# Category-conditioned causal attention, reaction-diffusion update and top-two expert mixing

A Trainium2 kernel in raw Bass, and a series of changes to it. Each change is traced through the code, then its result is given.

The kernel takes eight batch elements as four pairs, and each engine runs its own instruction stream, ordered against the others only by counting semaphores. A prologue loads the weights, builds masks and projections, and carries the first pair through attention and the reaction-diffusion update. A runtime `Fori` of three trips then interleaves sixteen expert slots of pair `f` (eight experts, two hidden halves each) with the attention and diffusion of pair `f + 1`, and an epilogue runs the last pair's experts. The tensor engine writes eight PSUM banks that the scalar and vector engines empty, GPSIMD masks keys and sums feature neighbours, and the sync engine stores `result` once per pair. Most waits carry a threshold computed from the pair and slot index, so that a buffer is rewritten only after the count of its earlier reads has been reached.

## The kernel

This version passes the check below.

~~~python
import concourse.bass as bass
from concourse import mybir
from contextlib import ExitStack
def adaln_attention_reaction_moe(
    nc: bass.Bass,
    x: bass.AP,
    category: bass.AP,
    coef_x: bass.AP,
    coef_y: bass.AP,
    coef_r: bass.AP,
    cond_w: bass.AP,
    cond_b: bass.AP,
    wq: bass.AP,
    bq: bass.AP,
    wk: bass.AP,
    bk: bass.AP,
    wv: bass.AP,
    bv: bass.AP,
    wo: bass.AP,
    bo: bass.AP,
    wq_lsr: bass.AP,
    wk_lsr: bass.AP,
    w_gate: bass.AP,
    w1: bass.AP,
    w2: bass.AP,
    w3: bass.AP,
    out: bass.AP,
):
    F32 = mybir.dt.float32
    F32R = mybir.dt.float32r
    BF16 = mybir.dt.bfloat16
    I32 = mybir.dt.int32
    U32 = mybir.dt.uint32
    ALU = mybir.AluOpType
    ACT = mybir.ActivationFunctionType
    AX = mybir.AxisListType.X
    B, T, D = x.shape
    CATS = cond_w.shape[0]
    H, DH, RANK = wq_lsr.shape
    E, _, HID = w1.shape
    PAIRS = B // 2
    HALF = B // 2
    QR = 4
    QC = H // QR
    SLOTS = 2 * E
    GROUPS = 2 * QR
    SCALE = float(RANK) ** -0.5
    MASKED = -1e30
    assert D == T == H * DH == 128 and HID == 256 and B == 8 and QC == 4
    ctx = ExitStack()
    with ctx:
        def sb(name, shape, dt=F32):
            return ctx.enter_context(nc.sbuf_tensor(name, shape, dt))
        def pb(name):
            return ctx.enter_context(nc.psum_tensor(name, [128, 512], F32))
        def sem(name):
            return ctx.enter_context(nc.semaphore(name))
        x_nat = sb("x_nat", [T, B, D])
        cond_w_sb = sb("cond_w_sb", [D, B, D])
        cond_b_sb = sb("cond_b_sb", [CATS, D])
        proj_w = sb("proj_w", [128, 3, D])
        wk_nat = sb("wk_nat", [128, D])
        lsr_nat = sb("lsr_nat", [128, 2, RANK])
        cols_in = sb("cols_in", [128, 3])
        bo_rows = sb("bo_rows", [T, D])
        cat_row = sb("cat_row", [1, B], I32)
        cat_i = sb("cat_i", [CATS, B], I32)
        coef_rows = sb("coef_rows", [T, 3, B])
        w_gate_sb = sb("w_gate_sb", [D, E])
        w12_nat = sb("w12_nat", [D, 2, E, HID])
        w3_sb = sb("w3_sb", [128, E, 2, D])
        ident = sb("ident", [128, 128])
        ident_b = sb("ident_b", [128, 128], BF16)
        causal_b = sb("causal_b", [T, QC, T], BF16)
        head_rows = sb("head_rows", [128, H])
        stencil = sb("stencil", [T, T])
        part_i = sb("part_i", [CATS, 1], I32)
        part_f = sb("part_f", [CATS, 1])
        expert_i = sb("expert_i", [T, E], I32)
        expert_f = sb("expert_f", [T, E])
        proj_wT = sb("proj_wT", [D, 3, 128])
        lsrT = sb("lsrT", [RANK, 2, 128])
        fold = sb("fold", [128, 128])
        wkT = sb("wkT", [D, 128])
        bk_fold = sb("bk_fold", [128, 1])
        cat_f = sb("cat_f", [CATS, B])
        onehot = sb("onehot", [CATS, B])
        cond_bias = sb("cond_bias", [D, B])
        w12_hi = sb("w12_hi", [D, 2, E, HID], F32R)
        w12_lo = sb("w12_lo", [D, 2, E, HID], F32R)
        coef = sb("coef", [T, PAIRS, 4, 2])
        xT = sb("xT", [D, B, T])
        hT = sb("hT", [D, B, T])
        qk_all = sb("qk_all", [128, PAIRS, 2, 2 * T])
        v_all = sb("v_all", [T, PAIRS, 2, D])
        xbo_all = sb("xbo_all", [T, PAIRS, 2, D])
        qk = sb("qk", [128, 2, 2, T])
        k_head = sb("k_head", [128, 2, QR, QC, T])
        v_pad = sb("v_pad", [T, 2 * QC, 160])
        coef_p = sb("coef_p", [T, 4, 2])
        neg_max = sb("neg_max", [T, 2, QC])
        probs = sb("probs", [T, 2, QC, T])
        row_sum = sb("row_sum", [T, 2, QC, QR])
        inv_sum = sb("inv_sum", [T, 2 * H])
        probsT = sb("probsT", [T, 2, QC, T])
        yT_raw = sb("yT_raw", [128, 2, T])
        y_nat = sb("y_nat", [T, 2, D])
        yT = sb("yT", [128, 2, T])
        x1 = sb("x1", [T, 2, D + 2])
        side_sum = sb("side_sum", [T, 2, D])
        react = sb("react", [T, 2, D])
        react_x = sb("react_x", [T, 2, D])
        du_part = sb("du_part", [T, 2, D])
        du = sb("du", [T, 2, D])
        duT = sb("duT", [D, 2, T])
        duT_hi = sb("duT_hi", [D, 2 * T], F32R)
        duT_lo = sb("duT_lo", [D, 2 * T], F32R)
        logits = sb("logits", [T, 2, E])
        top8 = sb("top8", [T, 2, 8])
        top_i = sb("top_i", [T, 2, 8], U32)
        top_f = sb("top_f", [T, 2, 2])
        gap = sb("gap", [T, 2])
        gap_t = sb("gap_t", [T, 2])
        gate2 = sb("gate2", [T, 2, 2])
        pick = sb("pick", [T, 2, 2, E])
        gates = sb("gates", [T, 2, E])
        tanh_u = sb("tanh_u", [128, 2, 2 * T])
        silu_u = sb("silu_u", [128, 2, 2 * T])
        hidden = sb("hidden", [128, 2, 2, T])
        acc = sb("acc", [T, 2, D])
        result = sb("result", [T, 2, D])
        ps_uv = [pb("ps_uv0"), pb("ps_uv1")]
        ps_s = [pb("ps_s0"), pb("ps_s1")]
        ps_t = pb("ps_t")
        ps_y = [pb("ps_y0"), pb("ps_y1")]
        ps_m = pb("ps_m")
        in_x = [sem("in_x0"), sem("in_x1")]
        in_cat = sem("in_cat")
        in_cond_w = [sem(f"in_cond_w{b}") for b in range(B)]
        in_cond_b = sem("in_cond_b")
        in_proj = sem("in_proj")
        in_wk = sem("in_wk")
        in_lsr = sem("in_lsr")
        in_cols = sem("in_cols")
        in_rows = sem("in_rows")
        in_coef = sem("in_coef")
        in_gate = sem("in_gate")
        in_w12 = [sem("in_w1"), sem("in_w2")]
        in_w3 = sem("in_w3")
        c_id = sem("c_id")
        c_causal = sem("c_causal")
        c_heads = sem("c_heads")
        c_stencil = sem("c_stencil")
        c_iota = sem("c_iota")
        c_zero = sem("c_zero")
        proj_tr = sem("proj_tr")
        proj_cp = sem("proj_cp")
        lsr_tr = sem("lsr_tr")
        lsr_cp = sem("lsr_cp")
        fold_mm = sem("fold_mm")
        fold_cp = sem("fold_cp")
        wk_mm = sem("wk_mm")
        wk_cp = sem("wk_cp")
        cast_done = sem("cast_done")
        onehot_done = sem("onehot_done")
        cb_mm = sem("cb_mm")
        cb_cp = sem("cb_cp")
        coef_done = sem("coef_done")
        hi_done = sem("hi_done")
        lo_done = sem("lo_done")
        xbo_done = sem("xbo_done")
        xT_mm = sem("xT_mm")
        xT_cp = sem("xT_cp")
        hT_mm = sem("hT_mm")
        hT_cp = sem("hT_cp")
        q_mm = sem("q_mm")
        q_cp = sem("q_cp")
        k_mm = sem("k_mm")
        k_cp = sem("k_cp")
        v_mm = sem("v_mm")
        v_cp = sem("v_cp")
        qk_staged = sem("qk_staged")
        v_staged = sem("v_staged")
        k_masked = sem("k_masked")
        s_done = sem("s_done")
        max_done = sem("max_done")
        exp_done = sem("exp_done")
        pT_done = sem("pT_done")
        pT_cp = sem("pT_cp")
        av_done = sem("av_done")
        yraw_cp = sem("yraw_cp")
        inv_done = sem("inv_done")
        ytr_done = sem("ytr_done")
        ynorm_done = sem("ynorm_done")
        yT_mm = sem("yT_mm")
        yT_cp = sem("yT_cp")
        o_done = sem("o_done")
        x1_done = sem("x1_done")
        x1_edges = sem("x1_edges")
        lap_done = sem("lap_done")
        side_done = sem("side_done")
        coef_staged = sem("coef_staged")
        react_done = sem("react_done")
        rx_done = sem("rx_done")
        dup_done = sem("dup_done")
        du_done = sem("du_done")
        duT_mm = sem("duT_mm")
        duT_cp = sem("duT_cp")
        duh_cp = sem("duh_cp")
        dul_cp = sem("dul_cp")
        lg_mm = sem("lg_mm")
        top_done = sem("top_done")
        index_done = sem("index_done")
        index_f = sem("index_f")
        gate2_done = sem("gate2_done")
        picked = sem("picked")
        gates_done = sem("gates_done")
        gap_done = sem("gap_done")
        gap_tanh = sem("gap_tanh")
        uv_done = sem("uv_done")
        tanh_done = sem("tanh_done")
        silu_done = sem("silu_done")
        hid_done = sem("hid_done")
        y_done = sem("y_done")
        acc_done = sem("acc_done")
        out_done = sem("out_done")
        block = ctx.enter_context(nc.Block())
        @block.sync
        def _(sp):
            sp.dma_start(cat_row[:, :], category.rearrange("(a b) -> a b", a=1)).then_inc(in_cat, 16)
            sp.dma_start(x_nat[:, 0:HALF, :], x[0:HALF].rearrange("b t d -> t b d")).then_inc(in_x[0], 16)
            sp.wait_ge(in_cat, 16)
            for b in range(B):
                cat = sp.value_load(cat_row[0:1, b:b + 1], min_val=0, max_val=CATS - 1)
                sp.dma_start(cond_w_sb[:, b, :], cond_w[bass.ds(cat, 1), :, :].rearrange("a d h -> (a d) h"))\
                  .then_inc(in_cond_w[b], 16)
            sp.dma_start(x_nat[:, HALF:B, :], x[HALF:B].rearrange("b t d -> t b d")).then_inc(in_x[1], 16)
            for i, w in enumerate((w1, w2)):
                sp.dma_start(w12_nat[:, i, :, :], w.rearrange("e d h -> d e h")).then_inc(in_w12[i], 16)
            sp.dma_start(w3_sb[:, :, :, :], w3.rearrange("e (c h) d -> h e c d", c=2)).then_inc(in_w3, 16)
            with sp.Fori(0, PAIRS) as f:
                sp.wait_ge(acc_done, E * f + E)
                sp.dma_start(out[bass.ds(2 * f, 2)].rearrange("b t d -> t b d"), result[:, :, :])\
                  .then_inc(out_done, 16)
            sp.wait_ge(out_done, 16 * PAIRS)
        @block.gpsimd
        def _(pool):
            pool.memset(ident[:, :], 0.0).then_inc(c_id, 1)
            pool.memset(causal_b[:, :, :], 0.0).then_inc(c_causal, 1)
            pool.memset(head_rows[:, :], 1.0).then_inc(c_heads, 1)
            pool.memset(stencil[:, :], 0.0).then_inc(c_stencil, 1)
            pool.iota(part_i[:, :], pattern=[[0, 1]], base=0, channel_multiplier=1).then_inc(c_iota, 1)
            pool.iota(expert_i[:, :], pattern=[[1, E]], base=0, channel_multiplier=0).then_inc(c_iota, 1)
            pool.wait_ge(c_id, 1)
            pool.affine_select(out=ident[:, :], in_=ident[:, :], compare_op=ALU.not_equal, fill=1.0,
                               base=0, pattern=[[-1, 128]], channel_multiplier=1).then_inc(c_id, 1)
            pool.wait_ge(c_heads, 1)
            pool.affine_select(out=head_rows[:, :], in_=head_rows[:, :], compare_op=ALU.is_ge, fill=0.0,
                               base=0, pattern=[[-DH, H]], channel_multiplier=1).then_inc(c_heads, 1)
            pool.wait_ge(c_heads, 2)
            pool.affine_select(out=head_rows[:, :], in_=head_rows[:, :], compare_op=ALU.is_ge, fill=0.0,
                               base=DH - 1, pattern=[[DH, H]], channel_multiplier=-1).then_inc(c_heads, 1)
            pool.wait_ge(c_causal, 1)
            pool.affine_select(out=causal_b[:, :, :], in_=causal_b[:, :, :], compare_op=ALU.is_ge, fill=MASKED,
                               base=0, pattern=[[0, QC], [-1, T]], channel_multiplier=1).then_inc(c_causal, 1)
            for n, (first, size, base, value) in enumerate(
                    [(0, T, 0, -2.0), (0, T, 1, 1.0), (0, T, -1, 1.0), (0, 1, -1, 2.0), (T - 1, 1, 2 - T, 2.0)]):
                pool.wait_ge(c_stencil, n + 1)
                cells = stencil[:, first:first + size]
                pool.affine_select(out=cells, in_=cells, compare_op=ALU.not_equal, fill=value,
                                   base=base, pattern=[[-1, size]], channel_multiplier=1).then_inc(c_stencil, 1)
            def mask_keys(rows):
                for r in rows:
                    for c in range(QC):
                        last = pool.tensor_scalar(k_head[:, :, r, c, :], qk[:, 1, :, :],
                                                  head_rows[:, QR * c + r:QR * c + r + 1], 1.0, ALU.mult, ALU.mult)
                    last.then_inc(k_masked, 1)
            def sides(p):
                pool.wait_ge(x1_edges, p + 1)
                pool.tensor_tensor(side_sum[:, :, :], x1[:, :, 0:D], x1[:, :, 2:D + 2], ALU.add)\
                    .then_inc(side_done, 1)
            pool.wait_ge(c_heads, 3)
            pool.wait_ge(qk_staged, 1)
            mask_keys(range(QR))
            pool.wait_ge(in_rows, 16)
            for half in range(2):
                pool.wait_ge(in_x[half], 16)
                for b in range(HALF * half, HALF * half + HALF):
                    last = pool.tensor_tensor(xbo_all[:, b // 2, b % 2, :], x_nat[:, b, :], bo_rows[:, :], ALU.add)
                last.then_inc(xbo_done, 1)
            for q in range(QC):
                pool.wait_ge(hi_done, q + 1)
                pool.tensor_tensor(w12_lo[:, 1, 2 * q:2 * q + 2, :], w12_nat[:, 1, 2 * q:2 * q + 2, :],
                                   w12_hi[:, 1, 2 * q:2 * q + 2, :].bitcast(F32), ALU.subtract).then_inc(lo_done, 1)
            sides(0)
            pool.wait_ge(qk_staged, 2)
            mask_keys(range(QR))
            with pool.Fori(0, PAIRS - 1) as f:
                sides(f + 1)
                mask_keys(range(QR))
        @block.scalar
        def _(act):
            for i, w in enumerate((wq, wv, wo)):
                act.dma_start(proj_w[:, i, :], w).then_inc(in_proj, 16)
            for i, w in enumerate((wq_lsr, wk_lsr)):
                act.dma_start(lsr_nat[:, i, :], w.rearrange("h d r -> (h d) r")).then_inc(in_lsr, 16)
            act.dma_start(wk_nat[:, :], wk).then_inc(in_wk, 16)
            act.dma_start(cat_i[:, :], category.rearrange("(a b) -> a b", a=1).to_broadcast([CATS, B]))\
               .then_inc(in_cond_b, 16)
            act.dma_start(cond_b_sb[:, :], cond_b).then_inc(in_cond_b, 16)
            for i, v in enumerate((bq, bk, bv)):
                act.dma_start(cols_in[:, i:i + 1], v.rearrange("(p a) -> p a", a=1)).then_inc(in_cols, 16)
            act.dma_start(bo_rows[:, :], bo.rearrange("(a d) -> a d", a=1).to_broadcast([T, D])).then_inc(in_rows, 16)
            for i, v in enumerate((coef_x, coef_y, coef_r)):
                act.dma_start(coef_rows[:, i, :], v.rearrange("(a b) -> a b", a=1).to_broadcast([T, B]))\
                   .then_inc(in_coef, 16)
            act.dma_start(w_gate_sb[:, :], w_gate).then_inc(in_gate, 16)
            def exps(p, g):
                G = GROUPS * p + g
                act.wait_ge(max_done, G + 1)
                if g >= 2 or not isinstance(p, int):
                    act.wait_ge(pT_done, G - 1)
                for c in range(QC):
                    last = nc.scalar.activation(probs[:, g % 2, c, :], ps_s[g % 2][:, T * c:T * c + T], ACT.Exp,
                                                bias=neg_max[:, g % 2, c:c + 1],
                                                accum_out=row_sum[:, g // QR, c, g % QR:g % QR + 1])
                last.then_inc(exp_done, 1)
            def copy_probsT(p, g):
                G = GROUPS * p + g
                act.wait_ge(pT_done, G + 1)
                if g >= 2 or not isinstance(p, int):
                    act.wait_ge(av_done, G - 1)
                nc.scalar.activation(probsT[:, g % 2, :, :], ps_t[:, :].rearrange("j (c i) -> j c i", c=QC), ACT.Copy)\
                    .then_inc(pT_cp, 1)
            def copy_yT(p):
                act.wait_ge(yT_mm, p + 1)
                nc.scalar.activation(yT[:, :, :], ps_m[:, 0:2 * T].rearrange("h (b i) -> h b i", b=2), ACT.Identity,
                                     bias=cols_in[:, 2:3]).then_inc(yT_cp, 1)
            def reaction(p):
                act.wait_ge(x1_done, p + 1)
                act.wait_ge(coef_staged, p + 1)
                for b in range(2):
                    last = nc.scalar.activation(react[:, b, :], x1[:, b, 1:D + 1], ACT.Identity,
                                                scale=coef_p[:, 2, b:b + 1], bias=coef_p[:, 3, b:b + 1])
                last.then_inc(react_done, 1)
            def copy_duT(p):
                act.wait_ge(duT_mm, p + 1)
                nc.scalar.activation(duT[:, :, :], ps_m[:, 0:2 * T].rearrange("d (b s) -> d b s", b=2), ACT.Copy)\
                    .then_inc(duT_cp, 1)
            def tanh_slot(f, s):
                act.wait_ge(uv_done, SLOTS * f + s + 1)
                nc.scalar.activation(tanh_u[:, s % 2, :], ps_uv[s % 2][:, 0:2 * T], ACT.Tanh, scale=0.5)\
                    .then_inc(tanh_done, 1)
            def tanh_gap(f):
                act.wait_ge(gap_done, f + 1)
                nc.scalar.activation(gap_t[:, :], gap[:, :], ACT.Tanh, scale=0.5).then_inc(gap_tanh, 1)
            def copy_xT(half):
                act.wait_ge(xT_mm, half + 1)
                nc.scalar.activation(xT[:, HALF * half:HALF * half + HALF, :],
                                     ps_uv[0][:, :].rearrange("d (b t) -> d b t", b=HALF), ACT.Copy).then_inc(xT_cp, 1)
            def copy_q(half):
                act.wait_ge(q_mm, half + 1)
                nc.scalar.activation(qk_all[:, 2 * half:2 * half + 2, 0, :],
                                     ps_y[0][:, :].rearrange("h (p t) -> h p t", p=2), ACT.Identity,
                                     bias=cols_in[:, 0:1]).then_inc(q_cp, 1)
            def copy_v(half):
                act.wait_ge(v_mm, half + 1)
                nc.scalar.activation(v_all[:, 2 * half:2 * half + 2, :, :],
                                     ps_uv[0][:, :].rearrange("t (p b h) -> t p b h", p=2, b=2), ACT.Copy)\
                    .then_inc(v_cp, 1)
            def round_w12(q):
                if q == 0:
                    act.wait_ge(in_w12[0], 16)
                    act.wait_ge(in_w12[1], 16)
                nc.scalar.activation(w12_hi[:, :, 2 * q:2 * q + 2, :], w12_nat[:, :, 2 * q:2 * q + 2, :], ACT.Copy)\
                    .then_inc(hi_done, 1)
            act.wait_ge(lsr_tr, 1)
            nc.scalar.activation(lsrT[:, :, :], ps_s[1][0:RANK, 0:256].rearrange("r (i h) -> r i h", i=2), ACT.Copy)\
                .then_inc(lsr_cp, 1)
            copy_xT(0)
            act.wait_ge(in_cols, 48)
            copy_q(0)
            copy_v(0)
            fill = {0: [lambda: copy_xT(1)], 2: [lambda: copy_q(1)], 3: [lambda: copy_v(1), lambda: round_w12(0)],
                    4: [lambda: round_w12(1)], 5: [lambda: round_w12(2)], 6: [lambda: round_w12(3)]}
            for g in range(GROUPS + 1):
                if g < GROUPS:
                    exps(0, g)
                if g >= 1:
                    copy_probsT(0, g - 1)
                for step in fill.get(g, []):
                    step()
            copy_yT(0)
            reaction(0)
            copy_duT(0)
            with act.Fori(0, PAIRS - 1) as f:
                for s in range(SLOTS):
                    tanh_slot(f, s)
                    if s < GROUPS:
                        exps(f + 1, s)
                    if 1 <= s <= GROUPS:
                        copy_probsT(f + 1, s - 1)
                    if s == 0:
                        tanh_gap(f)
                    if s == 11:
                        copy_yT(f + 1)
                    if s == 12:
                        reaction(f + 1)
                    if s == 14:
                        copy_duT(f + 1)
            for s in range(SLOTS):
                tanh_slot(PAIRS - 1, s)
                if s == 0:
                    tanh_gap(PAIRS - 1)
        @block.vector
        def _(dve):
            def row_max(p, g):
                dve.wait_ge(s_done, GROUPS * p + g + 1)
                nc.vector.tensor_reduce(neg_max[:, g % 2, :], ps_s[g % 2][:, :].rearrange("i (c j) -> i c j", c=QC),
                                        AX, ALU.max, negate=True).then_inc(max_done, 1)
            def stage_pair(p, gone):
                dve.wait_ge(s_done, GROUPS * gone)
                nc.vector.tensor_copy(qk[:, :, :, :], qk_all[:, bass.ds(p, 1), :, :]
                                      .rearrange("h p i (b t) -> h (p i) b t", b=2)).then_inc(qk_staged, 1)
                dve.wait_ge(av_done, GROUPS * gone)
                nc.vector.tensor_copy(
                    v_pad[:, :, :].rearrange("j n (r x) -> j n r x", r=QR)[:, :, :, 0:DH],
                    v_all[:, bass.ds(p, 1), :, :].rearrange("j p b (c r d) -> j (p b c) r d", c=QC, r=QR))\
                    .then_inc(v_staged, 1)
            def copy_yraw(p, b):
                dve.wait_ge(av_done, GROUPS * p + QR * (b + 1))
                nc.vector.tensor_copy(yT_raw[:, b, :], ps_m[:, T * b:T * b + T]).then_inc(yraw_cp, 1)
            def invert_sums(p):
                dve.wait_ge(exp_done, GROUPS * (p + 1))
                nc.vector.reciprocal(inv_sum[:, :], row_sum[:, :, :, :].rearrange("i b c r -> i (b c r)"))\
                    .then_inc(inv_done, 1)
            def norm_y(p):
                dve.wait_ge(ytr_done, p + 1)
                dve.wait_ge(inv_done, p + 1)
                nc.vector.tensor_tensor(
                    y_nat[:, :, :].rearrange("i b (h d) -> i (b h) d", h=H),
                    ps_m[:, 0:2 * D].rearrange("i (n d) -> i n d", d=DH),
                    inv_sum[:, :].rearrange("i (n a) -> i n a", a=1).to_broadcast([T, 2 * H, DH]),
                    ALU.mult).then_inc(ynorm_done, 1)
            def first_residual(p):
                dve.wait_ge(o_done, p + 1)
                nc.vector.tensor_tensor(x1[:, :, 1:D + 1], ps_m[:, 0:2 * D].rearrange("t (b d) -> t b d", b=2),
                                        xbo_all[:, bass.ds(p, 1), :, :].rearrange("t p b d -> t (p b) d"),
                                        ALU.add).then_inc(x1_done, 1)
                dve.wait_ge(react_done, p)
                nc.vector.tensor_copy(coef_p[:, :, :], coef[:, bass.ds(p, 1), :, :]
                                      .rearrange("t p k b -> t (p k) b")).then_inc(coef_staged, 1)
                dve.wait_ge(x1_done, p + 1)
                nc.vector.tensor_copy(x1[:, :, 0:D + 2:D + 1], x1[:, :, 2:D:D - 3]).then_inc(x1_edges, 1)
            def diffuse(p):
                dve.wait_ge(react_done, p + 1)
                nc.vector.tensor_tensor(react_x[:, :, :], react[:, :, :], x1[:, :, 1:D + 1], ALU.mult)\
                    .then_inc(rx_done, 1)
                dve.wait_ge(side_done, p + 1)
                dve.wait_ge(rx_done, p + 1)
                for b in range(2):
                    nc.vector.scalar_tensor_tensor(du_part[:, b, :], side_sum[:, b, :], coef_p[:, 0, b:b + 1],
                                                   react_x[:, b, :], ALU.mult, ALU.add).then_inc(dup_done, 1)
                dve.wait_ge(lap_done, p + 1)
                for b in range(2):
                    dve.wait_ge(dup_done, 2 * p + b + 1)
                    last = nc.vector.scalar_tensor_tensor(du[:, b, :], ps_m[:, D * b:D * b + D],
                                                          coef_p[:, 1, b:b + 1], du_part[:, b, :],
                                                          ALU.mult, ALU.add)
                last.then_inc(du_done, 1)
            def split_duT(p):
                dve.wait_ge(uv_done, SLOTS * p)
                dve.wait_ge(duT_cp, p + 1)
                flat = duT[:, :, :].rearrange("d b t -> d (b t)")
                nc.vector.tensor_copy(duT_hi[:, :], flat).then_inc(duh_cp, 1)
                dve.wait_ge(duh_cp, p + 1)
                nc.vector.tensor_tensor(duT_lo[:, :], flat, duT_hi[:, :].bitcast(F32), ALU.subtract)\
                    .then_inc(dul_cp, 1)
            def rank_experts(f):
                dve.wait_ge(lg_mm, f + 1)
                nc.vector.tensor_copy(logits[:, :, :], ps_m[:, 0:2 * E].rearrange("t (b e) -> t b e", b=2))
                for b in range(2):
                    last = nc.vector.max(top8[:, b, :], ps_m[:, E * b:E * b + E])
                last.then_inc(top_done, 1)
                dve.wait_ge(top_done, f + 1)
                nc.vector.tensor_tensor(gap[:, :].rearrange("t (b a) -> t b a", a=1), top8[:, :, 0:1],
                                        top8[:, :, 1:2], ALU.subtract).then_inc(gap_done, 1)
                for b in range(2):
                    last = nc.vector.max_index(top_i[:, b, :], top8[:, b, :], logits[:, b, :])
                last.then_inc(index_done, 1)
                dve.wait_ge(index_done, f + 1)
                nc.vector.tensor_copy(top_f[:, :, :], top_i[:, :, 0:2]).then_inc(index_f, 1)
            def weigh_experts(f):
                dve.wait_ge(gap_tanh, f + 1)
                for k, sign in enumerate((0.25, -0.25)):
                    nc.vector.tensor_scalar(gate2[:, :, k:k + 1], gap_t[:, :].rearrange("t (b a) -> t b a", a=1),
                                            sign, 0.25, ALU.mult, ALU.add).then_inc(gate2_done, 1)
                dve.wait_ge(index_f, f + 1)
                dve.wait_ge(gate2_done, 2 * f + 2)
                for b in range(2):
                    for k in range(2):
                        nc.vector.tensor_scalar(pick[:, k, b, :], expert_f[:, :], top_f[:, b, k:k + 1],
                                                gate2[:, b, k:k + 1], ALU.is_equal, ALU.mult).then_inc(picked, 1)
                dve.wait_ge(picked, 4 * f + 4)
                nc.vector.tensor_tensor(gates[:, :, :], pick[:, 0, :, :], pick[:, 1, :, :], ALU.add)\
                    .then_inc(gates_done, 1)
            def silu(f, s):
                dve.wait_ge(tanh_done, SLOTS * f + s + 1)
                nc.vector.scalar_tensor_tensor(silu_u[:, s % 2, :], tanh_u[:, s % 2, :], 1.0,
                                               ps_uv[s % 2][:, 0:2 * T], ALU.add, ALU.mult).then_inc(silu_done, 1)
            def gate_hidden(f, s):
                dve.wait_ge(silu_done, SLOTS * f + s + 1)
                nc.vector.tensor_tensor(hidden[:, s % 2, :, :].rearrange("h b t -> h (b t)"), silu_u[:, s % 2, :],
                                        ps_uv[s % 2][:, 2 * T:4 * T], ALU.mult).then_inc(hid_done, 1)
            def add_expert(f, e):
                dve.wait_ge(y_done, SLOTS * f + 2 * e + 2)
                if e == 0:
                    dve.wait_ge(gates_done, f + 1)
                else:
                    dve.wait_ge(acc_done, E * f + e)
                if e == E - 1:
                    dve.wait_ge(out_done, 16 * f)
                for b in range(2):
                    base = x1[:, b, 1:D + 1] if e == 0 else acc[:, b, :]
                    into = result[:, b, :] if e == E - 1 else acc[:, b, :]
                    last = nc.vector.scalar_tensor_tensor(into, ps_y[e % 2][:, D * b:D * b + D],
                                                          gates[:, b, e:e + 1], base, ALU.mult, ALU.add)
                last.then_inc(acc_done, 1)
            def bias_h(half):
                dve.wait_ge(hT_mm, half + 1)
                part = slice(HALF * half, HALF * half + HALF)
                nc.vector.tensor_tensor(hT[:, part, :], ps_uv[1][:, :].rearrange("d (b t) -> d b t", b=HALF),
                                        cond_bias[:, part].rearrange("d (b a) -> d b a", a=1)
                                        .to_broadcast([D, HALF, T]), ALU.add).then_inc(hT_cp, 1)
            def bias_k(half):
                dve.wait_ge(k_mm, half + 1)
                nc.vector.tensor_scalar(qk_all[:, 2 * half:2 * half + 2, 1, :],
                                        ps_y[1][:, :].rearrange("h (p t) -> h p t", p=2), bk_fold[:, 0:1], None,
                                        ALU.add).then_inc(k_cp, 1)
            def w1_rest(q):
                dve.wait_ge(hi_done, q + 1)
                nc.vector.tensor_tensor(w12_lo[:, 0, 2 * q:2 * q + 2, :], w12_nat[:, 0, 2 * q:2 * q + 2, :],
                                        w12_hi[:, 0, 2 * q:2 * q + 2, :].bitcast(F32), ALU.subtract)\
                    .then_inc(lo_done, 1)
            nc.vector.memset(v_pad[:, :, :], 0.0).then_inc(c_zero, 1)
            dve.wait_ge(c_id, 2)
            nc.vector.tensor_copy(ident_b[:, :], ident[:, :]).then_inc(c_id, 1)
            dve.wait_ge(in_cond_b, 32)
            dve.wait_ge(c_iota, 2)
            nc.vector.tensor_copy(cat_f[:, :], cat_i[:, :]).then_inc(cast_done, 1)
            nc.vector.tensor_copy(part_f[:, :], part_i[:, :]).then_inc(cast_done, 1)
            nc.vector.tensor_copy(expert_f[:, :], expert_i[:, :]).then_inc(cast_done, 1)
            dve.wait_ge(cast_done, 3)
            nc.vector.tensor_scalar(onehot[:, :], cat_f[:, :], part_f[:, 0:1], None, ALU.is_equal)\
                .then_inc(onehot_done, 1)
            dve.wait_ge(proj_tr, 1)
            nc.vector.tensor_copy(proj_wT[:, :, :], ps_s[0][:, 0:384].rearrange("d (i h) -> d i h", i=3))\
                .then_inc(proj_cp, 1)
            dve.wait_ge(fold_mm, 1)
            dve.wait_ge(c_heads, 3)
            nc.vector.scalar_tensor_tensor(
                fold[:, :].rearrange("k (h d) -> k h d", h=H), ps_t[:, 0:128].rearrange("k (h d) -> k h d", h=H), SCALE,
                head_rows[:, :].rearrange("k (h a) -> k h a", a=1).to_broadcast([128, H, DH]), ALU.mult, ALU.mult)\
                .then_inc(fold_cp, 1)
            dve.wait_ge(cb_mm, 1)
            nc.vector.tensor_copy(cond_bias[:, :], ps_y[0][:, 0:B]).then_inc(cb_cp, 1)
            dve.wait_ge(cb_cp, 1)
            bias_h(0)
            dve.wait_ge(wk_mm, 1)
            nc.vector.tensor_copy(wkT[:, :], ps_y[1][:, 0:128]).then_inc(wk_cp, 1)
            nc.vector.tensor_copy(bk_fold[:, :], ps_y[1][:, 128:129]).then_inc(wk_cp, 1)
            dve.wait_ge(wk_cp, 2)
            bias_k(0)
            dve.wait_ge(k_cp, 1)
            dve.wait_ge(q_cp, 1)
            dve.wait_ge(v_cp, 1)
            dve.wait_ge(c_zero, 1)
            stage_pair(0, 0)
            dve.wait_ge(in_coef, 48)
            def rows(i):
                return coef_rows[:, i, :].rearrange("t (p b) -> t p b", b=2)
            nc.vector.tensor_copy(coef[:, :, 0, :], rows(0)).then_inc(coef_done, 1)
            nc.vector.tensor_copy(coef[:, :, 1, :], rows(1)).then_inc(coef_done, 1)
            nc.vector.tensor_scalar(coef[:, :, 2, :], rows(2), -1.0, None, ALU.mult).then_inc(coef_done, 1)
            nc.vector.scalar_tensor_tensor(coef[:, :, 3, :], rows(0), -2.0, rows(2), ALU.mult, ALU.add)\
                .then_inc(coef_done, 1)
            fill = {1: [lambda: bias_h(1)], 3: [lambda: bias_k(1), lambda: copy_yraw(0, 0)],
                    4: [lambda: w1_rest(0)], 5: [lambda: w1_rest(1), lambda: copy_yraw(0, 0)],
                    6: [lambda: w1_rest(2)], 7: [lambda: w1_rest(3)]}
            fill[3] = fill[3][:1]
            for g in range(GROUPS):
                row_max(0, g)
                for step in fill.get(g, []):
                    step()
            copy_yraw(0, 1)
            invert_sums(0)
            norm_y(0)
            dve.wait_ge(k_cp, 2)
            dve.wait_ge(q_cp, 2)
            dve.wait_ge(v_cp, 2)
            stage_pair(1, 1)
            dve.wait_ge(xbo_done, 2)
            dve.wait_ge(coef_done, 4)
            first_residual(0)
            diffuse(0)
            split_duT(0)
            with dve.Fori(0, PAIRS - 1) as f:
                for s in range(SLOTS):
                    silu(f, s)
                    if s < GROUPS:
                        row_max(f + 1, s)
                    gate_hidden(f, s)
                    if s == 0:
                        rank_experts(f)
                    if s == 1:
                        weigh_experts(f)
                    if s >= 2 and s % 2 == 0:
                        add_expert(f, s // 2 - 1)
                    if s == 5:
                        copy_yraw(f + 1, 0)
                    if s == 9:
                        copy_yraw(f + 1, 1)
                        invert_sums(f + 1)
                    if s == 10:
                        norm_y(f + 1)
                        stage_pair((f + 2) % PAIRS, f + 2)
                    if s == 12:
                        first_residual(f + 1)
                    if s == 13:
                        diffuse(f + 1)
                    if s == 15:
                        split_duT(f + 1)
                add_expert(f, E - 1)
            for s in range(SLOTS):
                silu(PAIRS - 1, s)
                gate_hidden(PAIRS - 1, s)
                if s == 0:
                    rank_experts(PAIRS - 1)
                if s == 1:
                    weigh_experts(PAIRS - 1)
                if s >= 2 and s % 2 == 0:
                    add_expert(PAIRS - 1, s // 2 - 1)
            add_expert(PAIRS - 1, E - 1)
        @block.tensor
        def _(pe):
            mm = nc.tensor.matmul
            def transpose_x(half):
                pe.wait_ge(in_x[half], 16)
                if half:
                    pe.wait_ge(v_cp, half)
                for b in range(HALF):
                    last = nc.tensor.transpose(ps_uv[0][:, T * b:T * b + T], x_nat[:, HALF * half + b, :], ident[:, :])
                last.then_inc(xT_mm, 1)
            def condition(half):
                pe.wait_ge(xT_cp, half + 1)
                pe.wait_ge(hT_cp, half)
                for b in range(HALF):
                    pe.wait_ge(in_cond_w[HALF * half + b], 16)
                    last = mm(ps_uv[1][:, T * b:T * b + T], cond_w_sb[:, HALF * half + b, :],
                              xT[:, HALF * half + b, :], start=True, stop=True)
                last.then_inc(hT_mm, 1)
            def project_q(half):
                pe.wait_ge(hT_cp, half + 1)
                pe.wait_ge(q_cp, half)
                mm(ps_y[0][:, :], proj_wT[:, 0, :], hT[:, HALF * half:HALF * half + HALF, :],
                   start=True, stop=True).then_inc(q_mm, 1)
            def project_k(half):
                pe.wait_ge(k_cp, half)
                mm(ps_y[1][:, :], wkT[:, :], hT[:, HALF * half:HALF * half + HALF, :],
                   start=True, stop=True).then_inc(k_mm, 1)
            def project_v(half):
                pe.wait_ge(xT_cp, half + 1)
                for b in range(HALF):
                    last = mm(ps_uv[0][:, D * b:D * b + D], hT[:, HALF * half + b, :], proj_wT[:, 1, :],
                              start=True, stop=True)
                last.then_inc(v_mm, 1)
            def scores(p, g):
                G = GROUPS * p + g
                b, r = g // QR, g % QR
                pe.wait_ge(k_masked, QR * p + r + 1)
                if g >= 2 or not isinstance(p, int):
                    pe.wait_ge(exp_done, G - 1)
                mm(ps_s[g % 2][:, :], ident_b[:, :], causal_b[:, :, :], start=True, stop=False)
                mm(ps_s[g % 2][:, :], qk[:, 0, b, :], k_head[:, b, r, :, :], start=False, stop=True)\
                    .then_inc(s_done, 1)
            def transpose_probs(p, g):
                G = GROUPS * p + g
                pe.wait_ge(exp_done, G + 1)
                pe.wait_ge(pT_cp, G)
                for c in range(QC):
                    last = nc.tensor.transpose(ps_t[:, T * c:T * c + T], probs[:, g % 2, c, :], ident[:, :])
                last.then_inc(pT_done, 1)
            def weigh_values(p, g):
                b, r = g // QR, g % QR
                pe.wait_ge(pT_cp, GROUPS * p + g + 1)
                if g == 0:
                    pe.wait_ge(v_staged, p + 1)
                    pe.wait_ge(top_done, p)
                if g == QR:
                    pe.wait_ge(yraw_cp, 2 * p + 1)
                for c in range(QC):
                    last = mm(ps_m[32 * c:32 * c + 32, T * b:T * b + T], v_pad[:, QC * b + c, 32 * r:32 * r + 32],
                              probsT[:, g % 2, c, :], start=r == 0, stop=r == QR - 1)
                last.then_inc(av_done, 1)
            def transpose_y(p):
                pe.wait_ge(yraw_cp, 2 * p + 2)
                for b in range(2):
                    last = nc.tensor.transpose(ps_m[:, D * b:D * b + D], yT_raw[:, b, :], ident[:, :])
                last.then_inc(ytr_done, 1)
            def transpose_y_back(p):
                pe.wait_ge(ynorm_done, p + 1)
                for b in range(2):
                    last = nc.tensor.transpose(ps_m[:, T * b:T * b + T], y_nat[:, b, :], ident[:, :])
                last.then_inc(yT_mm, 1)
            def project_out(p):
                pe.wait_ge(yT_cp, p + 1)
                for b in range(2):
                    last = mm(ps_m[:, D * b:D * b + D], yT[:, b, :], proj_wT[:, 2, :], start=True, stop=True)
                last.then_inc(o_done, 1)
            def laplace_tokens(p):
                pe.wait_ge(x1_done, p + 1)
                mm(ps_m[:, 0:2 * D], stencil[:, :], x1[:, :, 1:D + 1], start=True, stop=True).then_inc(lap_done, 1)
            def transpose_du(p):
                pe.wait_ge(du_done, p + 1)
                for b in range(2):
                    last = nc.tensor.transpose(ps_m[:, T * b:T * b + T], du[:, b, :], ident[:, :])
                last.then_inc(duT_mm, 1)
            def score_experts(p):
                pe.wait_ge(duT_cp, p + 1)
                for b in range(2):
                    last = mm(ps_m[:, E * b:E * b + E], duT[:, b, :], w_gate_sb[:, :], start=True, stop=True)
                last.then_inc(lg_mm, 1)
            def expert_up(f, s):
                e, c = s // 2, s % 2
                if s == 0:
                    pe.wait_ge(dul_cp, f + 1)
                if s >= 2:
                    pe.wait_ge(hid_done, SLOTS * f + s - 1)
                for i in range(2):
                    w_hi = w12_hi[:, i, e, 128 * c:128 * c + 128]
                    w_lo = w12_lo[:, i, e, 128 * c:128 * c + 128]
                    into = ps_uv[s % 2][:, 2 * T * i:2 * T * i + 2 * T]
                    mm(into, w_hi, duT_hi[:, :], start=True, stop=False)
                    mm(into, w_hi, duT_lo[:, :], start=False, stop=False)
                    last = mm(into, w_lo, duT_hi[:, :], start=False, stop=True)
                last.then_inc(uv_done, 1)
            def expert_down(f, s):
                e, c = s // 2, s % 2
                pe.wait_ge(hid_done, SLOTS * f + s + 1)
                if s == 0:
                    pe.wait_ge(acc_done, E * f)
                elif c == 0 and e >= 2:
                    pe.wait_ge(acc_done, E * f + e - 1)
                for b in range(2):
                    last = mm(ps_y[e % 2][:, D * b:D * b + D], hidden[:, s % 2, b, :], w3_sb[:, e, c, :],
                              start=c == 0 and b == 0, stop=c == 1, skip_group_check=True)
                last.then_inc(y_done, 1)
            pe.wait_ge(c_id, 2)
            pe.wait_ge(in_proj, 48)
            for i in range(3):
                last = nc.tensor.transpose(ps_s[0][:, 128 * i:128 * i + 128], proj_w[:, i, :], ident[:, :])
            last.then_inc(proj_tr, 1)
            pe.wait_ge(in_lsr, 32)
            for i in range(2):
                last = nc.tensor.transpose(ps_s[1][0:RANK, 128 * i:128 * i + 128], lsr_nat[:, i, :], ident[:, :])
            last.then_inc(lsr_tr, 1)
            transpose_x(0)
            pe.wait_ge(lsr_cp, 1)
            mm(ps_t[:, 0:128], lsrT[:, 1, :], lsrT[:, 0, :], start=True, stop=True).then_inc(fold_mm, 1)
            pe.wait_ge(onehot_done, 1)
            mm(ps_y[0][:, 0:B], cond_b_sb[:, :], onehot[:, :], start=True, stop=True).then_inc(cb_mm, 1)
            condition(0)
            pe.wait_ge(fold_cp, 1)
            pe.wait_ge(in_wk, 16)
            pe.wait_ge(in_cols, 48)
            mm(ps_y[1][:, 0:128], wk_nat[:, :], fold[:, :], start=True, stop=True)
            mm(ps_y[1][:, 128:129], fold[:, :], cols_in[:, 1:2], start=True, stop=True).then_inc(wk_mm, 1)
            pe.wait_ge(proj_cp, 1)
            pe.wait_ge(cb_cp, 1)
            project_q(0)
            pe.wait_ge(wk_cp, 2)
            project_k(0)
            project_v(0)
            pe.wait_ge(c_id, 3)
            pe.wait_ge(c_causal, 2)
            fill = {0: transpose_x, 1: condition, 2: project_q, 3: lambda half: (project_k(half), project_v(half))}
            for g in range(GROUPS + 2):
                if g < GROUPS:
                    scores(0, g)
                if 1 <= g <= GROUPS:
                    transpose_probs(0, g - 1)
                if g >= 2:
                    weigh_values(0, g - 2)
                if g in fill:
                    fill[g](1)
            transpose_y(0)
            transpose_y_back(0)
            project_out(0)
            pe.wait_ge(c_stencil, 6)
            laplace_tokens(0)
            transpose_du(0)
            pe.wait_ge(in_gate, 16)
            score_experts(0)
            pe.wait_ge(lo_done, 2 * QC)
            pe.wait_ge(in_w3, 16)
            with pe.Fori(0, PAIRS - 1) as f:
                for s in range(SLOTS):
                    expert_up(f, s)
                    if s < GROUPS:
                        scores(f + 1, s)
                    if s == SLOTS - 1:
                        score_experts(f + 1)
                    if s >= 1:
                        expert_down(f, s - 1)
                    if 1 <= s <= GROUPS:
                        transpose_probs(f + 1, s - 1)
                    if 2 <= s <= GROUPS + 1:
                        weigh_values(f + 1, s - 2)
                    if s == 10:
                        transpose_y(f + 1)
                    if s == 11:
                        transpose_y_back(f + 1)
                    if s == 12:
                        project_out(f + 1)
                    if s == 13:
                        laplace_tokens(f + 1)
                    if s == 14:
                        transpose_du(f + 1)
                expert_down(f, SLOTS - 1)
            for s in range(SLOTS):
                expert_up(PAIRS - 1, s)
                if s >= 1:
                    expert_down(PAIRS - 1, s - 1)
            expert_down(PAIRS - 1, SLOTS - 1)
_INS = ["x", "itok_B_0_63", "condB_zX", "condB_zY", "condB_zR", "L0_cond_W", "L0_cond_b", "L0_attn_Wq", "L0_attn_bq",
        "L0_attn_Wk", "L0_attn_bk", "L0_attn_Wv", "L0_attn_bv", "L0_attn_Wo", "L0_attn_bo", "L0_attn_Wq_lsr",
        "L0_attn_Wk_lsr", "L0_ffn_Wg", "L0_ffn_W1", "L0_ffn_W2", "L0_ffn_W3"]
_OUT = ((8, 128, 128), "float32")
def kernel(**inputs):
    import numpy as _np
    import concourse.bacc as _bacc
    from concourse import mybir as _mybir
    from concourse.bass_utils import run_bass_kernel_spmd as _run
    nc = _bacc.Bacc("TRN2", target_bir_lowering=False, num_devices=1)
    arrays, args = {}, []
    for name in _INS:
        a = _np.ascontiguousarray(inputs[name])
        arrays[f"in_{name}_dram"] = a
        args.append(nc.dram_tensor(f"in_{name}_dram", a.shape, _mybir.dt.from_np(a.dtype), kind="ExternalInput").ap())
    shape, dtype = _OUT
    args.append(nc.dram_tensor("out_dram", shape, _mybir.dt.from_np(_np.dtype(dtype)), kind="ExternalOutput").ap())
    adaln_attention_reaction_moe(nc, *args)
    r = _run(nc, [arrays], core_ids=[0])
    return r.results[0]["out_dram"]
~~~

## The check

Each version is built for the chip and then run in the instruction-level simulator with its race detector on. The run must end, and the outputs must be finite and agree with the reference within bounds. A version can fail by a data race (a PSUM bank conflict among them), a semaphore race, a deadlock, NaN or inf, wrong values, a read of memory that it has not written, or a refusal by the build. The simulator fills memory that was never written with NaN and refuses most reads of bytes that still belong to an earlier tile.

## Change 1, to the kernel above

~~~diff
--- before.py
+++ after.py
@@ -242,7 +242,7 @@
                 sp.wait_ge(acc_done, E * f + E)
                 sp.dma_start(out[bass.ds(2 * f, 2)].rearrange("b t d -> t b d"), result[:, :, :])\
                   .then_inc(out_done, 16)
-            sp.wait_ge(out_done, 16 * PAIRS)
+            sp.wait_ge(out_done, 16 * PAIRS + 1)
         @block.gpsimd
         def _(pool):
             pool.memset(ident[:, :], 0.0).then_inc(c_id, 1)
@@ -345,6 +345,8 @@
                 last.then_inc(react_done, 1)
             def copy_duT(p):
                 act.wait_ge(duT_mm, p + 1)
+                if not isinstance(p, int):
+                    act.wait_ge(uv_done, SLOTS * p)
                 nc.scalar.activation(duT[:, :, :], ps_m[:, 0:2 * T].rearrange("d (b s) -> d b s", b=2), ACT.Copy)\
                     .then_inc(duT_cp, 1)
             def tanh_slot(f, s):
@@ -419,10 +421,12 @@
                 nc.vector.tensor_reduce(neg_max[:, g % 2, :], ps_s[g % 2][:, :].rearrange("i (c j) -> i c j", c=QC),
                                         AX, ALU.max, negate=True).then_inc(max_done, 1)
             def stage_pair(p, gone):
-                dve.wait_ge(s_done, GROUPS * gone)
+                if gone is not None:
+                    dve.wait_ge(s_done, GROUPS * gone)
                 nc.vector.tensor_copy(qk[:, :, :, :], qk_all[:, bass.ds(p, 1), :, :]
                                       .rearrange("h p i (b t) -> h (p i) b t", b=2)).then_inc(qk_staged, 1)
-                dve.wait_ge(av_done, GROUPS * gone)
+                if gone is not None:
+                    dve.wait_ge(av_done, GROUPS * gone)
                 nc.vector.tensor_copy(
                     v_pad[:, :, :].rearrange("j n (r x) -> j n r x", r=QR)[:, :, :, 0:DH],
                     v_all[:, bass.ds(p, 1), :, :].rearrange("j p b (c r d) -> j (p b c) r d", c=QC, r=QR))\
@@ -447,7 +451,8 @@
                 nc.vector.tensor_tensor(x1[:, :, 1:D + 1], ps_m[:, 0:2 * D].rearrange("t (b d) -> t b d", b=2),
                                         xbo_all[:, bass.ds(p, 1), :, :].rearrange("t p b d -> t (p b) d"),
                                         ALU.add).then_inc(x1_done, 1)
-                dve.wait_ge(react_done, p)
+                if not isinstance(p, int):
+                    dve.wait_ge(react_done, p)
                 nc.vector.tensor_copy(coef_p[:, :, :], coef[:, bass.ds(p, 1), :, :]
                                       .rearrange("t p k b -> t (p k) b")).then_inc(coef_staged, 1)
                 dve.wait_ge(x1_done, p + 1)
@@ -469,7 +474,8 @@
                                                           ALU.mult, ALU.add)
                 last.then_inc(du_done, 1)
             def split_duT(p):
-                dve.wait_ge(uv_done, SLOTS * p)
+                if not isinstance(p, int):
+                    dve.wait_ge(uv_done, SLOTS * p)
                 dve.wait_ge(duT_cp, p + 1)
                 flat = duT[:, :, :].rearrange("d b t -> d (b t)")
                 nc.vector.tensor_copy(duT_hi[:, :], flat).then_inc(duh_cp, 1)
@@ -519,7 +525,7 @@
                 else:
                     dve.wait_ge(acc_done, E * f + e)
                 if e == E - 1:
-                    dve.wait_ge(out_done, 16 * f)
+                    dve.wait_ge(out_done, 16 * f + 1)
                 for b in range(2):
                     base = x1[:, b, 1:D + 1] if e == 0 else acc[:, b, :]
                     into = result[:, b, :] if e == E - 1 else acc[:, b, :]
@@ -653,7 +659,8 @@
                 last.then_inc(xT_mm, 1)
             def condition(half):
                 pe.wait_ge(xT_cp, half + 1)
-                pe.wait_ge(hT_cp, half)
+                if half:
+                    pe.wait_ge(hT_cp, half)
                 for b in range(HALF):
                     pe.wait_ge(in_cond_w[HALF * half + b], 16)
                     last = mm(ps_uv[1][:, T * b:T * b + T], cond_w_sb[:, HALF * half + b, :],
@@ -661,11 +668,13 @@
                 last.then_inc(hT_mm, 1)
             def project_q(half):
                 pe.wait_ge(hT_cp, half + 1)
-                pe.wait_ge(q_cp, half)
+                if half:
+                    pe.wait_ge(q_cp, half)
                 mm(ps_y[0][:, :], proj_wT[:, 0, :], hT[:, HALF * half:HALF * half + HALF, :],
                    start=True, stop=True).then_inc(q_mm, 1)
             def project_k(half):
-                pe.wait_ge(k_cp, half)
+                if half:
+                    pe.wait_ge(k_cp, half)
                 mm(ps_y[1][:, :], wkT[:, :], hT[:, HALF * half:HALF * half + HALF, :],
                    start=True, stop=True).then_inc(k_mm, 1)
             def project_v(half):
@@ -686,7 +695,8 @@
             def transpose_probs(p, g):
                 G = GROUPS * p + g
                 pe.wait_ge(exp_done, G + 1)
-                pe.wait_ge(pT_cp, G)
+                if g >= 1 or not isinstance(p, int):
+                    pe.wait_ge(pT_cp, G)
                 for c in range(QC):
                     last = nc.tensor.transpose(ps_t[:, T * c:T * c + T], probs[:, g % 2, c, :], ident[:, :])
                 last.then_inc(pT_done, 1)
@@ -695,7 +705,8 @@
                 pe.wait_ge(pT_cp, GROUPS * p + g + 1)
                 if g == 0:
                     pe.wait_ge(v_staged, p + 1)
-                    pe.wait_ge(top_done, p)
+                    if not isinstance(p, int):
+                        pe.wait_ge(top_done, p)
                 if g == QR:
                     pe.wait_ge(yraw_cp, 2 * p + 1)
                 for c in range(QC):
@@ -740,16 +751,12 @@
                     w_hi = w12_hi[:, i, e, 128 * c:128 * c + 128]
                     w_lo = w12_lo[:, i, e, 128 * c:128 * c + 128]
                     into = ps_uv[s % 2][:, 2 * T * i:2 * T * i + 2 * T]
-                    mm(into, w_hi, duT_hi[:, :], start=True, stop=False)
-                    mm(into, w_hi, duT_lo[:, :], start=False, stop=False)
-                    last = mm(into, w_lo, duT_hi[:, :], start=False, stop=True)
+                    last = mm(into, w12_nat[:, i, e, 128 * c:128 * c + 128], duT[:, :, :], start=True, stop=True)
                 last.then_inc(uv_done, 1)
             def expert_down(f, s):
                 e, c = s // 2, s % 2
                 pe.wait_ge(hid_done, SLOTS * f + s + 1)
-                if s == 0:
-                    pe.wait_ge(acc_done, E * f)
-                elif c == 0 and e >= 2:
+                if c == 0 and e >= 2:
                     pe.wait_ge(acc_done, E * f + e - 1)
                 for b in range(2):
                     last = mm(ps_y[e % 2][:, D * b:D * b + D], hidden[:, s % 2, b, :], w3_sb[:, e, c, :],
~~~

The change raises both `out_done` thresholds by one, guards several waits, removes the slot-zero `acc_done` wait in `expert_down`, makes `expert_up` multiply `w12_nat` by `duT`, and adds a `uv_done` wait to `copy_duT`. Two things are to be checked: whether `out_done` can reach `16 * f + 1` before the matching last `add_expert` proceeds, and whether `copy_duT` overwrites `duT` only after `expert_up` has read it.

The only lines that add to `out_done` are the sync engine's stores, 16 per trip. With eight experts, the first store waits for `acc_done` 8. Experts 0 to 6 bring that count to 7, and the eighth comes from `add_expert(0, 7)`. That call now stands behind `dve.wait_ge(out_done, 16 * f + 1)`, which is 1 at f = 0. The store needs the call and the call needs the store, so `out_done` stays 0. The tensor engine enters its next trip and stops at `hid_done` 17 while the count is 16. GPSIMD stops at `x1_edges` 3 while it is 2.

`copy_duT(f + 1)` now waits for `uv_done` 16(f+1), the count of `expert_up(f, 15)`, so it follows the reads of `duT`. That call waits only for `hid_done` 16f+14 and precedes `score_experts(f + 1)`, so no circle arises there.

The final threshold of 65 against four stores' 64 is a second fault, but the sync engine is held in its first trip and never reaches it. With the first pair's last expert held, every stream halts there or in the next trip.

Verdict: it deadlocks.

Result: the version deadlocked.

~~~text
DeadlockException: Deadlock detected!
simulate(): machine quiescent with 27 timeline(s) still parked — deadlock:
  core 0 I-1038: parked on SemWait { wait: SyncWait { sync_type: semaphore, id: 198, ant_name: Some("out_done"), wait_mode: sem_ge_reg, wait_value: None, wait_reg: Some("DVE_tmp_759") }, receive_overhead_ns: 7 }
  core 0 I-1039: parked on DeviceAcquire { device: Engine { engine: DVE, component: WAIT_STAGE }, role: OTHER, parts: DeviceParts { mask: 65535, mode: 0 } }
  core 0 I-1040: parked on DeviceAcquire { device: Engine { engine: DVE, component: WAIT_STAGE }, role: OTHER, parts: DeviceParts { mask: 65535, mode: 0 } }
  core 0 I-1407: parked on DeviceAcquire { device: Engine { engine: PE, component: WAIT_STAGE }, role: OTHER, parts: DeviceParts { mask: 65535, mode: 0 } }
[cut]
~~~

## Change 2, to the kernel above

~~~diff
--- before.py
+++ after.py
@@ -695,7 +695,8 @@
                 pe.wait_ge(pT_cp, GROUPS * p + g + 1)
                 if g == 0:
                     pe.wait_ge(v_staged, p + 1)
-                    pe.wait_ge(top_done, p)
+                    if not isinstance(p, int):
+                        pe.wait_ge(top_done, p)
                 if g == QR:
                     pe.wait_ge(yraw_cp, 2 * p + 1)
                 for c in range(QC):
@@ -747,9 +748,7 @@
             def expert_down(f, s):
                 e, c = s // 2, s % 2
                 pe.wait_ge(hid_done, SLOTS * f + s + 1)
-                if s == 0:
-                    pe.wait_ge(acc_done, E * f)
-                elif c == 0 and e >= 2:
+                if c == 0 and e >= 2:
                     pe.wait_ge(acc_done, E * f + e - 1)
                 for b in range(2):
                     last = mm(ps_y[e % 2][:, D * b:D * b + D], hidden[:, s % 2, b, :], w3_sb[:, e, c, :],
~~~

The change issues the `top_done` wait in `weigh_values` only for loop pairs and removes from `expert_down` the `acc_done` wait at slot zero. Two things are to be checked: whether the `hid_done` wait in `expert_down` orders its writes to `ps_y` after the previous pair's `add_expert` reads, and whether the first pair's `weigh_values` needs no `top_done` count before it writes `ps_m`.

`expert_down(f, 0)` writes `ps_y[0]` and `expert_down(f, 2)` writes `ps_y[1]`, behind `hid_done` 16f+1 and 16f+3. Their last readers are the previous pair's `add_expert` calls for experts 6 and 7. Expert 7's call waits for expert 6's `acc_done` count and is issued ahead of `gate_hidden(f, 0)`, which makes count 16f+1. The Trainium skill's TensorE page gives VectorE a strict FIFO queue, so that count follows both reads. At f = 0 the removed threshold was 0, and the prologue's readers of `ps_y` are covered because the vector engine waits for `q_cp` 2 and `k_cp` 2 before `stage_pair(1, 1)`.

`top_done` rises only in `rank_experts`, first called in the loop. For p = 0 the skipped threshold is 0. The prologue's setup matmuls write `ps_s`, `ps_t`, `ps_y` and `ps_uv`, so `weigh_values(0, 0)` is the first writer of `ps_m` and has no reader to respect. In the loop `f + 1` comes from the runtime index, is no Python `int`, and keeps the wait that orders `ps_m` after `rank_experts(f)`.

Verdict: it passes the check.

Result: the version passed the check.

## Change 3, on top of change 2

~~~diff
--- before.py
+++ after.py
@@ -242,7 +242,7 @@
                 sp.wait_ge(acc_done, E * f + E)
                 sp.dma_start(out[bass.ds(2 * f, 2)].rearrange("b t d -> t b d"), result[:, :, :])\
                   .then_inc(out_done, 16)
-            sp.wait_ge(out_done, 16 * PAIRS)
+            sp.wait_ge(out_done, 16 * PAIRS + 1)
         @block.gpsimd
         def _(pool):
             pool.memset(ident[:, :], 0.0).then_inc(c_id, 1)
@@ -419,10 +419,12 @@
                 nc.vector.tensor_reduce(neg_max[:, g % 2, :], ps_s[g % 2][:, :].rearrange("i (c j) -> i c j", c=QC),
                                         AX, ALU.max, negate=True).then_inc(max_done, 1)
             def stage_pair(p, gone):
-                dve.wait_ge(s_done, GROUPS * gone)
+                if gone is not None:
+                    dve.wait_ge(s_done, GROUPS * gone)
                 nc.vector.tensor_copy(qk[:, :, :, :], qk_all[:, bass.ds(p, 1), :, :]
                                       .rearrange("h p i (b t) -> h (p i) b t", b=2)).then_inc(qk_staged, 1)
-                dve.wait_ge(av_done, GROUPS * gone)
+                if gone is not None:
+                    dve.wait_ge(av_done, GROUPS * gone)
                 nc.vector.tensor_copy(
                     v_pad[:, :, :].rearrange("j n (r x) -> j n r x", r=QR)[:, :, :, 0:DH],
                     v_all[:, bass.ds(p, 1), :, :].rearrange("j p b (c r d) -> j (p b c) r d", c=QC, r=QR))\
@@ -447,7 +449,8 @@
                 nc.vector.tensor_tensor(x1[:, :, 1:D + 1], ps_m[:, 0:2 * D].rearrange("t (b d) -> t b d", b=2),
                                         xbo_all[:, bass.ds(p, 1), :, :].rearrange("t p b d -> t (p b) d"),
                                         ALU.add).then_inc(x1_done, 1)
-                dve.wait_ge(react_done, p)
+                if not isinstance(p, int):
+                    dve.wait_ge(react_done, p)
                 nc.vector.tensor_copy(coef_p[:, :, :], coef[:, bass.ds(p, 1), :, :]
                                       .rearrange("t p k b -> t (p k) b")).then_inc(coef_staged, 1)
                 dve.wait_ge(x1_done, p + 1)
@@ -469,7 +472,8 @@
                                                           ALU.mult, ALU.add)
                 last.then_inc(du_done, 1)
             def split_duT(p):
-                dve.wait_ge(uv_done, SLOTS * p)
+                if not isinstance(p, int):
+                    dve.wait_ge(uv_done, SLOTS * p)
                 dve.wait_ge(duT_cp, p + 1)
                 flat = duT[:, :, :].rearrange("d b t -> d (b t)")
                 nc.vector.tensor_copy(duT_hi[:, :], flat).then_inc(duh_cp, 1)
@@ -519,7 +523,7 @@
                 else:
                     dve.wait_ge(acc_done, E * f + e)
                 if e == E - 1:
-                    dve.wait_ge(out_done, 16 * f)
+                    dve.wait_ge(out_done, 16 * f + 1)
                 for b in range(2):
                     base = x1[:, b, 1:D + 1] if e == 0 else acc[:, b, :]
                     into = result[:, b, :] if e == E - 1 else acc[:, b, :]
@@ -543,6 +547,7 @@
                                         w12_hi[:, 0, 2 * q:2 * q + 2, :].bitcast(F32), ALU.subtract)\
                     .then_inc(lo_done, 1)
             nc.vector.memset(v_pad[:, :, :], 0.0).then_inc(c_zero, 1)
+            nc.vector.memset(result[:, :, :], 0.0).then_inc(out_done, 1)
             dve.wait_ge(c_id, 2)
             nc.vector.tensor_copy(ident_b[:, :], ident[:, :]).then_inc(c_id, 1)
             dve.wait_ge(in_cond_b, 32)
@@ -575,7 +580,7 @@
             dve.wait_ge(q_cp, 1)
             dve.wait_ge(v_cp, 1)
             dve.wait_ge(c_zero, 1)
-            stage_pair(0, 0)
+            stage_pair(0, None)
             dve.wait_ge(in_coef, 48)
             def rows(i):
                 return coef_rows[:, i, :].rearrange("t (p b) -> t p b", b=2)
@@ -653,7 +658,8 @@
                 last.then_inc(xT_mm, 1)
             def condition(half):
                 pe.wait_ge(xT_cp, half + 1)
-                pe.wait_ge(hT_cp, half)
+                if half:
+                    pe.wait_ge(hT_cp, half)
                 for b in range(HALF):
                     pe.wait_ge(in_cond_w[HALF * half + b], 16)
                     last = mm(ps_uv[1][:, T * b:T * b + T], cond_w_sb[:, HALF * half + b, :],
@@ -661,11 +667,13 @@
                 last.then_inc(hT_mm, 1)
             def project_q(half):
                 pe.wait_ge(hT_cp, half + 1)
-                pe.wait_ge(q_cp, half)
+                if half:
+                    pe.wait_ge(q_cp, half)
                 mm(ps_y[0][:, :], proj_wT[:, 0, :], hT[:, HALF * half:HALF * half + HALF, :],
                    start=True, stop=True).then_inc(q_mm, 1)
             def project_k(half):
-                pe.wait_ge(k_cp, half)
+                if half:
+                    pe.wait_ge(k_cp, half)
                 mm(ps_y[1][:, :], wkT[:, :], hT[:, HALF * half:HALF * half + HALF, :],
                    start=True, stop=True).then_inc(k_mm, 1)
             def project_v(half):
@@ -686,7 +694,8 @@
             def transpose_probs(p, g):
                 G = GROUPS * p + g
                 pe.wait_ge(exp_done, G + 1)
-                pe.wait_ge(pT_cp, G)
+                if g >= 1 or not isinstance(p, int):
+                    pe.wait_ge(pT_cp, G)
                 for c in range(QC):
                     last = nc.tensor.transpose(ps_t[:, T * c:T * c + T], probs[:, g % 2, c, :], ident[:, :])
                 last.then_inc(pT_done, 1)
@@ -741,9 +750,7 @@
                     w_hi = w12_hi[:, i, e, 128 * c:128 * c + 128]
                     w_lo = w12_lo[:, i, e, 128 * c:128 * c + 128]
                     into = ps_uv[s % 2][:, 2 * T * i:2 * T * i + 2 * T]
-                    mm(into, w_hi, duT_hi[:, :], start=True, stop=False)
-                    mm(into, w_hi, duT_lo[:, :], start=False, stop=False)
-                    last = mm(into, w_lo, duT_hi[:, :], start=False, stop=True)
+                    last = mm(into, w12_nat[:, i, e, 128 * c:128 * c + 128], duT[:, :, :], start=True, stop=True)
                 last.then_inc(uv_done, 1)
             def expert_down(f, s):
                 e, c = s // 2, s % 2
~~~

The change has a memset of `result` add one to `out_done`, raises the `out_done` thresholds by one, guards several waits, and makes `expert_up` multiply `w12_nat` by `duT`. Two things are to be checked: whether `out_done` correctly counts the memset and the stores together at every wait, and whether `copy_duT` writes the next pair's `duT` only after the last `expert_up` of the current pair has read it.

`out_done` receives 1 from the memset of `result` and 16 from each of four stores, 65 in all, which is the final threshold. At the last expert the threshold is 16f+1. With the memset, f-1 whole stores and one store at 15, the count is 1 + 16(f-1) + 15 = 16f, one short. Each wait therefore means the memset and f whole stores. At f = 0 the memset alone supplies the 1, so no circle arises.

`expert_up` now reads `duT` itself in every slot. On the tensor engine, slot 14 ends with `transpose_du(f + 1)`, which raises `duT_mm` to f+2, and slot 15 then runs `expert_up(f, 15)`. On the scalar engine, `copy_duT(f + 1)` sits in slot 14 and waits only for that `duT_mm` count. Before it, `tanh_slot(f, 14)` has seen `uv_done` 16f+15, which covers slots up to 14. Nothing the scalar engine has waited for covers slot 15's two matmuls. The `uv_done` wait in `split_duT` guards `duT_hi` and `duT_lo`, not `duT`. The copy can write the next pair's `duT` while expert 7's second half still reads the current one: a data race.

Verdict: it fails with a data race.

Result: the version failed with a data race.

~~~text
RaceCondition: Single-core race (core 0)
WRITE(duT) without proper synchronization with prior op READ(duT) which is PE instruction #277, but this WRITE is only synchronized with PE instructions through #275.
Prior Instruction I-1685 :  PE Matmult out=[dt.float32@ps_uv1_set+256:[[512, 128], [1, 256]]] in=[dt.float32@duT_set:[[256, 128], [1, 256]], dt.float32@w12_nat_set+3968:[[4096, 128], [1, 128]]] start_tensor_calc=True stop_tensor_calc=True tile_size=(128, 128) tile_position=(0, 0)  update:S[uv_done]++1
Current Instruction I-601 : ACT Activation wait:S[duT_mm]>=R[Activation_tmp_580] out=[dt.float32@duT_set:[[256, 128], [1, 256]]] in=[dt.float32@ps_m_set:[[512, 128], [1, 256]], 0, 1, 0] func=ActivationFunctionType.Copy  update:S[duT_cp]++1
~~~

## Change 4, to the kernel above

~~~diff
--- before.py
+++ after.py
@@ -447,7 +447,8 @@
                 nc.vector.tensor_tensor(x1[:, :, 1:D + 1], ps_m[:, 0:2 * D].rearrange("t (b d) -> t b d", b=2),
                                         xbo_all[:, bass.ds(p, 1), :, :].rearrange("t p b d -> t (p b) d"),
                                         ALU.add).then_inc(x1_done, 1)
-                dve.wait_ge(react_done, p)
+                if not isinstance(p, int):
+                    dve.wait_ge(react_done, p)
                 nc.vector.tensor_copy(coef_p[:, :, :], coef[:, bass.ds(p, 1), :, :]
                                       .rearrange("t p k b -> t (p k) b")).then_inc(coef_staged, 1)
                 dve.wait_ge(x1_done, p + 1)
@@ -469,7 +470,8 @@
                                                           ALU.mult, ALU.add)
                 last.then_inc(du_done, 1)
             def split_duT(p):
-                dve.wait_ge(uv_done, SLOTS * p)
+                if not isinstance(p, int):
+                    dve.wait_ge(uv_done, SLOTS * p)
                 dve.wait_ge(duT_cp, p + 1)
                 flat = duT[:, :, :].rearrange("d b t -> d (b t)")
                 nc.vector.tensor_copy(duT_hi[:, :], flat).then_inc(duh_cp, 1)
@@ -653,7 +655,8 @@
                 last.then_inc(xT_mm, 1)
             def condition(half):
                 pe.wait_ge(xT_cp, half + 1)
-                pe.wait_ge(hT_cp, half)
+                if half:
+                    pe.wait_ge(hT_cp, half)
                 for b in range(HALF):
                     pe.wait_ge(in_cond_w[HALF * half + b], 16)
                     last = mm(ps_uv[1][:, T * b:T * b + T], cond_w_sb[:, HALF * half + b, :],
@@ -686,7 +689,8 @@
             def transpose_probs(p, g):
                 G = GROUPS * p + g
                 pe.wait_ge(exp_done, G + 1)
-                pe.wait_ge(pT_cp, G)
+                if g >= 1 or not isinstance(p, int):
+                    pe.wait_ge(pT_cp, G)
                 for c in range(QC):
                     last = nc.tensor.transpose(ps_t[:, T * c:T * c + T], probs[:, g % 2, c, :], ident[:, :])
                 last.then_inc(pT_done, 1)
~~~

The change puts Python conditions around the waits on `react_done`, `uv_done`, `hT_cp` and `pT_cp` in `first_residual`, `split_duT`, `condition` and `transpose_probs`. Two things are to be checked: whether every wait skipped at build time has a threshold of zero, and whether the `f + 1` passed inside each `Fori` is not a Python `int`, so that the loop keeps its waits.

`first_residual` and `split_duT` are called with the literal 0 or with `f + 1`. At 0 the skipped thresholds are `react_done` 0 and `uv_done` 16 · 0 = 0. `condition` is called with 0 and, through `fill`, with 1. `if half:` drops `hT_cp` 0 and keeps `hT_cp` 1, which holds the second half's write to `ps_uv[1]` behind `bias_h(0)`. `transpose_probs(0, 0)` drops `pT_cp` 8 · 0 + 0 = 0, and groups 1 to 7 keep thresholds 1 to 7. A semaphore never stands below zero, so each skipped wait would have been met at once and ordered nothing.

`f` is the index of a runtime `Fori`, whose body is built once for three trips and whose thresholds are computed from that index. `f + 1` is thus an expression and not a Python `int`, and `exps` already relies on the same test for groups 0 and 1. The loop keeps `react_done` f+1 before `coef_p` is rewritten, `uv_done` 16(f+1) before `duT_hi` is rewritten, and `pT_cp` 8(f+1)+g before `ps_t` is rewritten. Every wait that can block is still issued.

Verdict: it passes the check.

Result: the version passed the check.

## Change 5, on top of change 2

~~~diff
--- before.py
+++ after.py
@@ -695,8 +695,7 @@
                 pe.wait_ge(pT_cp, GROUPS * p + g + 1)
                 if g == 0:
                     pe.wait_ge(v_staged, p + 1)
-                    if not isinstance(p, int):
-                        pe.wait_ge(top_done, p)
+                    pe.wait_ge(top_done, p)
                 if g == QR:
                     pe.wait_ge(yraw_cp, 2 * p + 1)
                 for c in range(QC):
@@ -741,9 +740,7 @@
                     w_hi = w12_hi[:, i, e, 128 * c:128 * c + 128]
                     w_lo = w12_lo[:, i, e, 128 * c:128 * c + 128]
                     into = ps_uv[s % 2][:, 2 * T * i:2 * T * i + 2 * T]
-                    mm(into, w_hi, duT_hi[:, :], start=True, stop=False)
-                    mm(into, w_hi, duT_lo[:, :], start=False, stop=False)
-                    last = mm(into, w_lo, duT_hi[:, :], start=False, stop=True)
+                    last = mm(into, w12_nat[:, i, e, 128 * c:128 * c + 128], duT[:, :, :], start=True, stop=True)
                 last.then_inc(uv_done, 1)
             def expert_down(f, s):
                 e, c = s // 2, s % 2
~~~

The change restores the unconditional `top_done` wait in `weigh_values` and replaces the three split matmuls in `expert_up` with one that reads `w12_nat` and `duT`. Two things are to be checked: whether the waits before the first `expert_up` guarantee that `w12_nat` has landed, and whether `copy_duT` for the next pair is ordered after every `expert_up` read of `duT` for the current one.

Before its loop the tensor engine runs `pe.wait_ge(lo_done, 2 * QC)`, a count of 8. GPSIMD gives four of these counts and the vector engine four, each after `hi_done` q+1. `round_w12(0)` on the scalar engine raises the first `hi_done` only after 16 on both `in_w12` semaphores, each fed by one load. `w12_nat` has therefore landed before the first `expert_up`. The restored `top_done` wait has threshold 0 for the first pair and cannot block.

`duT` is a single buffer, rewritten for pair f+1 by `copy_duT(f + 1)` in the scalar engine's slot 14. Its one wait is `duT_mm` f+2, raised by `transpose_du(f + 1)` at the end of the tensor engine's slot 14. The matmuls of `expert_up(f, 15)`, which now take `duT[:, :, :]` as moving operand, are issued after that transpose. The scalar engine has by then waited for `uv_done` 16f+15 in `tanh_slot(f, 14)`, and waits for 16f+16 only in `tanh_slot(f, 15)`, behind the copy. No semaphore places the copy after slot 15's reads, so the write to `duT` races with the last matmuls of expert 7.

Verdict: it fails with a data race.

Result: the version failed with a data race.

~~~text
RaceCondition: Single-core race (core 0)
WRITE(duT) without proper synchronization with prior op READ(duT) which is PE instruction #277, but this WRITE is only synchronized with PE instructions through #275.
Prior Instruction I-1693 :  PE Matmult out=[dt.float32@ps_uv1_set+256:[[512, 128], [1, 256]]] in=[dt.float32@duT_set:[[256, 128], [1, 256]], dt.float32@w12_nat_set+3968:[[4096, 128], [1, 128]]] start_tensor_calc=True stop_tensor_calc=True tile_size=(128, 128) tile_position=(0, 0)  update:S[uv_done]++1
Current Instruction I-601 : ACT Activation wait:S[duT_mm]>=R[Activation_tmp_580] out=[dt.float32@duT_set:[[256, 128], [1, 256]]] in=[dt.float32@ps_m_set:[[512, 128], [1, 256]], 0, 1, 0] func=ActivationFunctionType.Copy  update:S[duT_cp]++1
~~~
